# A change to a kernel

A Trainium2 kernel in Tile for eight cores. Each change is traced through the code before it is run; then its result is given, and at the end why.

## The inputs

From the reference program:

~~~python
kernel_name = 'mk_xattn_ffn_d1_seqx_r4_84614f'
~~~

The reference program's inputs, by name, type and shape, before any split over the cores:

~~~text
x: bfloat16 [8, 512, 512]
ctx_512: bfloat16 [8, 64, 128]
L0_xattn_Wq: bfloat16 [512, 512]
L0_xattn_Wkv_expand: bfloat16 [1024, 128]
L0_xattn_Wout: bfloat16 [512, 512]
L0_ffn_router_w: bfloat16 [8, 512]
L0_ffn_wg: bfloat16 [8, 512, 256]
L0_ffn_wu: bfloat16 [8, 512, 256]
L0_ffn_wd: bfloat16 [8, 256, 512]
L0_ffn_sg_w: bfloat16 [512, 256]
L0_ffn_sg_b: bfloat16 [256]
L0_ffn_su_w: bfloat16 [512, 256]
L0_ffn_su_b: bfloat16 [256]
L0_ffn_sd_w: bfloat16 [256, 512]
L0_ffn_sd_b: bfloat16 [512]
~~~

## The kernel

This version passes the check below.

~~~python
import concourse.bass as bass
import concourse.tile as tile
from concourse import mybir
from concourse.libnrt import PhysicalAddress, get_dma_mask_from_physical, logical_to_physical_core_id
from concourse.masks import make_identity
BF = mybir.dt.bfloat16
F32 = mybir.dt.float32
U32 = mybir.dt.uint32
ALU = mybir.AluOpType
ACT = mybir.ActivationFunctionType
AX = mybir.AxisListType
EXPERTS = 8
NEG = -1.0e30
def input_shard_spec():
    cores = ("core_a", "core_b", "hbm")
    return {"x": (cores, None, None), "ctx_512": (cores, None, None)}
def kernel(tc, ins, outs):
    nc = tc.nc
    ins = {k: v[:] for k, v in ins.items()}
    out = outs[0][:]
    ctxs = []
    def pool(cm):
        p = cm.__enter__()
        ctxs.append(cm)
        return p
    const = pool(tc.sbuf_pool(name="const", bufs=1))
    work = pool(tc.sbuf_pool(name="work", bufs=2))
    small = pool(tc.sbuf_pool(name="small", bufs=4))
    ps = pool(tc.psum_pool(name="ps", bufs=8))
    def bank(shape, dt=F32):
        return ps.tile(shape, dt, name="bank", tag="bank")
    xt = const.tile([128, 4, 512], BF, name="xt")
    ctxT = const.tile([128, 2, 64], BF, name="ctxT")
    wkvT = const.tile([128, 1, 1024], BF, name="wkvT")
    wqT = const.tile([128, 4, 512], BF, name="wqT", tag="wqT")
    woT = const.tile([128, 4, 512], BF, name="woT")
    for c in (0, 1):
        nc.sync.dma_start(out=xt[:, c, :], in_=ins["x"][0, c * 128:(c + 1) * 128, :])
    nc.sync.dma_start_transpose(out=wqT[:], in_=ins["L0_xattn_Wq"])
    nc.sync.dma_start_transpose(out=wkvT[:], in_=ins["L0_xattn_Wkv_expand"])
    nc.sync.dma_start_transpose(out=ctxT[:, 0:1, :], in_=ins["ctx_512"][0])
    for c in (2, 3):
        nc.sync.dma_start(out=xt[:, c, :], in_=ins["x"][0, c * 128:(c + 1) * 128, :])
    nc.sync.dma_start_transpose(out=woT[:], in_=ins["L0_xattn_Wout"])
    rw_n = const.tile([8, 512], BF, name="rw_n")
    nc.sync.dma_start(out=rw_n[:], in_=ins["L0_ffn_router_w"])
    NE = EXPERTS + 1
    wgA = const.tile([128, NE, 4, 256], BF, name="wgA")
    wuA = const.tile([128, NE, 4, 256], BF, name="wuA")
    wdA = const.tile([128, NE, 2, 512], BF, name="wdA")
    wg, wu, wd = ([w[:, e] for e in range(NE)] for w in (wgA, wuA, wdA))
    sgb = const.tile([128, 2], BF, name="sgb")
    sub = const.tile([128, 2], BF, name="sub")
    sdb = const.tile([128, 512], BF, name="sdb")
    for e in [8] + list(range(8)):
        g_s = ins["L0_ffn_sg_w"] if e == 8 else ins["L0_ffn_wg"][e]
        u_s = ins["L0_ffn_su_w"] if e == 8 else ins["L0_ffn_wu"][e]
        d_s = ins["L0_ffn_sd_w"] if e == 8 else ins["L0_ffn_wd"][e]
        nc.sync.dma_start(out=wg[e][:], in_=g_s.rearrange("(c p) i -> p c i", p=128))
        nc.sync.dma_start(out=wu[e][:], in_=u_s.rearrange("(c p) i -> p c i", p=128))
        nc.sync.dma_start(out=wd[e][:], in_=d_s.rearrange("(c p) h -> p c h", p=128))
        if e == 8:
            with nc.allow_non_contiguous_dma("bias columns"):
                nc.sync.dma_start(out=sgb[:], in_=ins["L0_ffn_sg_b"].rearrange("(c p) -> p c", p=128))
                nc.sync.dma_start(out=sub[:], in_=ins["L0_ffn_su_b"].rearrange("(c p) -> p c", p=128))
            nc.sync.dma_start(out=sdb[:], in_=ins["L0_ffn_sd_b"].rearrange("(a h) -> a h", a=1).to_broadcast([128, 512]))
    E = mybir.EngineType
    ctxs.append(tc.manual_schedule(engines={E.PE, E.Activation, E.DVE, E.Pool}))
    ctxs[-1].__enter__()
    ident = const.tile([128, 128], BF, name="ident")
    make_identity(nc, ident[:])
    half = const.tile([128, 1], F32, name="half")
    nc.gpsimd.memset(half[:], -0.5)
    junk = const.tile([128, 512], BF, name="junk")
    warm = const.tile([128, 512], BF, name="warm")
    nc.vector.memset(warm[:], 0.0)
    kbd = const.tile([128, 4, 4, 64], BF, name="kbd")
    nc.vector.memset(kbd[:], 0.0)
    vbd = const.tile([128, 8, 66], BF, name="vbd")
    nc.vector.memset(vbd[:], 0.0)
    mrow = const.tile([128, 512], BF, name="mrow")
    nc.vector.memset(mrow[:], 0.0)
    mask_t = const.tile([128, 8, 64], BF, name="mask_t")
    nc.gpsimd.memset(mask_t[:], 0.0)
    nc.gpsimd.affine_select(out=mask_t[:], in_=mask_t[:], compare_op=ALU.is_ge, fill=NEG, base=0,
                            pattern=[[0, 8], [-1, 64]], channel_multiplier=1)
    sel = const.tile([128, 8, 2, 64], BF, name="sel")
    nc.gpsimd.memset(sel[:], 0.0)
    nc.gpsimd.memset(vbd[0:64, :, 64:65], 1.0)
    nc.gpsimd.memset(vbd[64:128, :, 65:66], 1.0)
    def mm(o, l, r, start=True, stop=True):
        nc.tensor.matmul(o, lhsT=l, rhs=r, start=start, stop=stop)
    wb = bank([128, 512])
    for i in range(9):
        mm(wb[:], warm[:, 0:128], warm[:])
    def ln_stats(src):
        st = small.tile([128, 6], F32, name="st")
        nc.vector.bn_stats(out=st[:], in_=src)
        mv = small.tile([128, 2], F32, name="mv")
        nc.vector.bn_aggr(out=mv[:], in_=st[:])
        rs = small.tile([128, 1], F32, name="rs")
        nc.vector.tensor_scalar_add(rs[:], mv[:, 1:2], 1e-5)
        nc.gpsimd.tensor_tensor(out=rs[:], in0=rs[:], in1=half[:], op=ALU.pow)
        return mv, rs
    def ln_norm(src, dst, s):
        nc.vector.tensor_scalar(out=dst, in0=src, scalar1=s[0][:, 0:1], scalar2=s[1][:], op0=ALU.subtract, op1=ALU.mult)
    def ln_sum_act(src):
        sm = small.tile([128, 1], F32, name="sm")
        nc.scalar.activation(junk[:], src, ACT.Identity, accum_out=sm[:])
        nm = small.tile([128, 1], F32, name="nm")
        nc.gpsimd.tensor_scalar_mul(nm[:], sm[:], -1.0 / 512)
        return nm
    def ln_sq_act(src, nm):
        sq = small.tile([128, 1], F32, name="sq")
        nc.scalar.activation(junk[:], src, ACT.Square, bias=nm[:], accum_out=sq[:])
        nc.gpsimd.tensor_scalar(out=sq[:], in0=sq[:], scalar1=1.0 / 512, scalar2=1e-5, op0=ALU.mult, op1=ALU.add)
        nc.gpsimd.tensor_tensor(out=sq[:], in0=sq[:], in1=half[:], op=ALU.pow)
        return sq
    def ln_norm_act(src, dst, nm, rs):
        nb = small.tile([128, 1], F32, name="nb")
        nc.gpsimd.tensor_tensor(out=nb[:], in0=nm[:], in1=rs[:], op=ALU.mult)
        nc.scalar.activation(dst, src, ACT.Identity, bias=nb[:], scale=rs[:])
    def tpose(src, n=4):
        tp = bank([128, 4, 128], BF)
        for h in range(n):
            nc.tensor.transpose(tp[:, h, :], src(h), ident[:])
        return tp
    vec, act = nc.vector.tensor_copy, nc.scalar.copy
    SL, SP, NT = 56, 64, 96
    xhT = const.tile([128, 4, 512], BF, name="xhT")
    xh = [const.tile([128, 512], BF, name=f"xh{c}", tag=f"xh{c}") for c in range(4)]
    qT = const.tile([128, 4, 512], BF, name="qT", tag="qT")
    pT = const.tile([128, 8, 512], BF, name="pT", tag="pT")
    anT = const.tile([128, 4, 512], BF, name="anT")
    x1 = const.tile([128, 4, 512], F32, name="x1")
    x2 = const.tile([128, 4, 512], BF, name="x2")
    x2T = const.tile([128, 4, 512], BF, name="x2T")
    s1, s2, nmax, ans, opb, stb, shb, avb, scb, qpb, gub = ({} for _ in range(11))
    def xh_t(c, eng):
        tp = tpose(lambda h: xh[c][:, h * 128:(h + 1) * 128])
        eng(xhT[:, :, c * 128:(c + 1) * 128], tp[:])
    def xh_n(c):
        ln_norm(xt[:, c, :], xh[c][:], s1[c])
    def tk(hf):
        return slice(hf * 256, hf * 256 + 256)
    def q_part(hf, i, o):
        if o == 0:
            qpb[hf, i] = bank([128, 2, 256])
        oc = 2 * i + o
        for h in range(4):
            mm(qpb[hf, i][:, o, :], wqT[:, h, oc * 128:(oc + 1) * 128], xhT[:, h, tk(hf)], h == 0, h == 3)
    def q_out(hf, i, eng):
        eng(qT[:, 2 * i:2 * i + 2, tk(hf)], qpb.pop((hf, i))[:])
    def q_mm(hf, i, eng):
        q_part(hf, i, 0)
        q_part(hf, i, 1)
        q_out(hf, i, eng)
    def q_chunk(c, ocs, eng=None):
        if ocs[0] == 0:
            qpb[c] = bank([128, 4, 128])
        for oc in ocs:
            for h in range(4):
                mm(qpb[c][:, oc, :], wqT[:, h, oc * 128:(oc + 1) * 128], xhT[:, h, c * 128:(c + 1) * 128], h == 0, h == 3)
        if eng:
            eng(qT[:, :, c * 128:(c + 1) * 128], qpb.pop(c)[:])
    def scores(c, hf):
        if hf == 0:
            nmax[c] = small.tile([128, 16], BF, name="nmax")
        sp = bank([128, 8, 64])
        flat = sp[:].rearrange("p a b -> p (a b)")
        for o in range(2):
            oc = 2 * hf + o
            mm(flat[:, o * 256:(o + 1) * 256], qT[:, oc, c * 128:(c + 1) * 128],
               kbd[:, oc].rearrange("p a b -> p (a b)"), o == 0, (o == 1 and c > 0))
        if c == 0:
            mm(flat, ident[:], mask_t[:].rearrange("p a b -> p (a b)"), False, True)
        scb[c, hf] = sp
    def s_max(c, hf):
        sp = scb.pop((c, hf))
        nc.vector.tensor_reduce(out=nmax[c][:, 8 * hf:8 * hf + 8], in_=sp[:], axis=AX.X, op=ALU.max, negate=True)
    def nmax_t(hf, eng):
        tp = bank([16, 2, 128], BF)
        for j in range(2):
            nc.tensor.transpose(tp[:, j, :], nmax[2 * hf + j][:], ident[:])
        eng(mrow[0:16, tk(hf)], tp[:].rearrange("p a b -> p (a b)"))
    def st_main(hf, k):
        sp = stb[hf, k] = bank([128, 2, 256])
        for j in range(2):
            mm(sp[:, j, :], kbd[:, k, 2 * j:2 * j + 2, :].rearrange("p a b -> p (a b)"), qT[:, k, tk(hf)], j == 0, False)
    def st_fin(hf, k):
        sp = stb.pop((hf, k))
        for j in range(2):
            mm(sp[:, j, :], sel[:, 2 * k + j].rearrange("p a b -> p (a b)"), mrow[:, tk(hf)], False, j == 1)
        nc.scalar.activation(pT[:, 2 * k:2 * k + 2, tk(hf)], sp[:], ACT.Exp)
    def av_mm(c, hf):
        ap_ = avb[c, hf] = bank([128, 4, 66])
        for g in range(4):
            mm(ap_[:, g, :], pT[:, 4 * hf + g, c * 128:(c + 1) * 128], vbd[:, 4 * hf + g, :])
    def av_dv(c0, hf):
        rcs = [small.tile([128, 4, 2], F32, name="rc") for _ in range(2)]
        for j in range(2):
            nc.vector.reciprocal(rcs[j][:], avb[c0 + j, hf][:, :, 64:66])
        for j in range(2):
            an = small.tile([128, 4, 2, 32], BF, name="an")
            nc.vector.tensor_tensor(out=an[:], in0=avb.pop((c0 + j, hf))[:, :, 0:64].rearrange("p g (j d) -> p g j d", j=2),
                                    in1=rcs[j][:].unsqueeze(3).to_broadcast([128, 4, 2, 32]), op=ALU.mult)
            ans[c0 + j, hf] = an[:].rearrange("p g j d -> p (g j d)")
    def av(c0, hf):
        av_mm(c0, hf)
        av_mm(c0 + 1, hf)
        av_dv(c0, hf)
    def an_t(c, hf, eng):
        tp = bank([128, 2, 128], BF)
        for o in range(2):
            nc.tensor.transpose(tp[:, o, :], ans[c, hf][:, o * 128:(o + 1) * 128], ident[:])
        eng(anT[:, 2 * hf:2 * hf + 2, c * 128:(c + 1) * 128], tp[:])
    def o_mm(c):
        op_ = opb[c] = bank([128, 512])
        if c < 2:
            mm(op_[:], ident[:], xt[:, c, :], True, False)
        for o in range(4):
            mm(op_[:], anT[:, o, c * 128:(c + 1) * 128], woT[:, o, :], c >= 2 and o == 0, o == 3)
        if c >= 2:
            nc.vector.tensor_tensor(out=x1[:, c, :], in0=op_[:], in1=xt[:, c, :], op=ALU.add)
    def o_stats(c):
        s2[c] = ln_stats(opb[c][:] if c < 2 else x1[:, c, :])
    def o_norm(c):
        ln_norm(x1[:, c, :], x2[:, c, :], s2[c])
    def x1_copy(c):
        act(x1[:, c, :], opb[c][:])
    def x1_bias(c):
        nc.gpsimd.tensor_tensor(out=x1[:, c, :], in0=x1[:, c, :], in1=sdb[:], op=ALU.add)
    def x2_t(c, eng):
        tp = tpose(lambda h: x2[:, c, h * 128:(h + 1) * 128])
        eng(x2T[:, :, c * 128:(c + 1) * 128], tp[:])
    lpb, msk, comb, lgs = {}, {}, {}, {}
    def rout(hf):
        lpb[hf] = bank([128, 2, 8])
        for j in range(2):
            c = 2 * hf + j
            for h in range(4):
                mm(lpb[hf][:, j, :], x2T[:, h, c * 128:(c + 1) * 128], rwT[:, h, :], h == 0, h == 3)
    def top2(hf):
        lg = lpb[hf]
        top = small.tile([128, 2, 8], F32, name="top")
        idx = small.tile([128, 2, 8], U32, name="idx")
        for j in range(2):
            nc.vector.max(out=top[:, j, :], in_=lg[:, j, :])
        for j in range(2):
            nc.vector.max_index(out=idx[:, j, :], in_max=top[:, j, :], in_values=lg[:, j, :])
        m0 = small.tile([128, 2, 8], F32, name="m0")
        m1 = small.tile([128, 2, 8], F32, name="m1")
        msk[hf] = small.tile([128, 2, 8], BF, name="msk")
        comb[hf] = small.tile([128, 2, 8], BF, name="comb")
        i8 = iota8[:].unsqueeze(1).to_broadcast([128, 2, 8])
        nc.vector.tensor_tensor(out=m0[:], in0=i8, in1=idx[:, :, 0:1].to_broadcast([128, 2, 8]), op=ALU.is_equal)
        nc.vector.tensor_tensor(out=m1[:], in0=i8, in1=idx[:, :, 1:2].to_broadcast([128, 2, 8]), op=ALU.is_equal)
        nc.vector.tensor_tensor(out=msk[hf][:], in0=m0[:], in1=m1[:], op=ALU.add)
    posms = const.tile([128, 4, 8], BF, name="posms")
    P = [const.tile([128, SP, 8], BF, name=f"P{c}", tag=f"xh{c}") for c in range(4)]
    Wa = const.tile([128, 4, 2, 8, 32], BF, name="Wa")
    def prefix(hf):
        pp = bank([128, 24])
        mm(pp[:, 0:16], tri[:], msk[hf][:].rearrange("p c e -> p (c e)"), True, False)
        mm(pp[:, 16:24], triK[:], msk[hf][:, 1, :], False, False)
        mm(pp[:, 16:24], onesK[:], msk[hf][:, 0, :], False, True)
        nc.vector.scalar_tensor_tensor(out=posms[:, 2 * hf:2 * hf + 2, :], in0=msk[hf][:], scalar=-200.0,
                                       in1=pp[:, 0:16].rearrange("p (c e) -> p c e", c=2), op0=ALU.mult, op1=ALU.add)
        posm1 = posms[:, 2 * hf + 1, :]
        nc.vector.scalar_tensor_tensor(out=posm1, in0=pp[:, 16:24], scalar=-1024.0 * NT, in1=posm1, op0=ALU.add, op1=ALU.max)
    def onehot(c):
        nc.vector.tensor_tensor(out=P[c][:], in0=(iota_s, iota_r)[c % 2][:], in1=posms[:, c, :].unsqueeze(1).to_broadcast([128, SP, 8]),
                                op=ALU.is_equal)
    def combs(hf):
        nc.vector.tensor_tensor(out=comb[hf][:], in0=msk[hf][:], in1=lpb[hf][:], op=ALU.mult)
    def overs(hf):
        nc.vector.scalar_tensor_tensor(out=over[:, 2 * hf:2 * hf + 2, :], in0=posms[:, 2 * hf:2 * hf + 2, :],
                                       scalar=float(SL - 200), in1=msk[hf][:], op0=ALU.is_ge, op1=ALU.mult)
    def weigh(hf):
        for j in range(2):
            c = 2 * hf + j
            nc.gpsimd.tensor_tensor(out=Wa[:, c].rearrange("t w e s -> t w s e"), in0=P[c][:].rearrange("t (w s) e -> t w s e", w=2),
                                    in1=comb[hf][:, j, :].unsqueeze(1).unsqueeze(1).to_broadcast([128, 2, 32, 8]), op=ALU.mult)
    over = const.tile([128, 4, 8], BF, name="over")
    cover = const.tile([128, 8, 4], F32, name="cover")
    ones_c = const.tile([128, 1], BF, name="ones_c")
    flag = const.tile([1, 1], mybir.dt.int32, name="flag")
    def overflow_sum():
        fb = bank([1, 32])
        mm(fb[:], ones_c[:], over[:].rearrange("p c e -> p (c e)"))
        nc.vector.tensor_reduce(out=flag[:], in_=fb[:], axis=AX.X, op=ALU.max)
    def overflow_experts():
        _, (n,) = nc.values_load_multi_w_load_instructions(
            flag[0:1, 0:1], engines=(E.PE, E.Activation, E.DVE, E.Pool, E.SP), min_val=0, max_val=128, bass_reorder=False)
        with tc.If(n > 0):
            for hf in range(2):
                nc.vector.tensor_tensor(out=cover[:, :, 2 * hf:2 * hf + 2].rearrange("p e c -> p c e"),
                                        in0=over[:, 2 * hf:2 * hf + 2, :], in1=comb[hf][:], op=ALU.mult)
            hd = const.tile([128, 3, 512], BF, name="hd", tag="pT")
            with tc.For_i(0, EXPERTS, 1) as e:
                for ic in range(2):
                    gp = bank([128, 512])
                    up = bank([128, 512])
                    for b, w in ((gp, wgA), (up, wuA)):
                        for h in range(4):
                            mm(b[:], w[:, bass.ds(e, 1), h, ic * 128:(ic + 1) * 128].rearrange("p a i -> p (a i)"), x2T[:, h, :],
                               h == 0, h == 3)
                    nc.scalar.activation(hd[:, 2, :], gp[:], ACT.Silu)
                    nc.vector.tensor_tensor(out=hd[:, ic, :], in0=up[:], in1=hd[:, 2, :], op=ALU.mult)
                for c in range(4):
                    yb = bank([128, 512])
                    for ic in range(2):
                        mm(yb[:], hd[:, ic, c * 128:(c + 1) * 128],
                           wdA[:, bass.ds(e, 1), ic, :].rearrange("p a i -> p (a i)"), ic == 0, ic == 1)
                    nc.vector.scalar_tensor_tensor(out=x1[:, c, :], in0=yb[:],
                                                   scalar=cover[:, bass.ds(e, 1), c:c + 1].rearrange("p a c -> p (a c)"),
                                                   in1=x1[:, c, :], op0=ALU.mult, op1=ALU.add)
    sbf = const.tile([128, 4], F32, name="sbf")
    hs = const.tile([128, 2, 512], BF, name="hs")
    def sh_mm(hf, ic, parts=(0, 1)):
        if 0 in parts:
            shb[hf, ic] = bank([128, 2, 256])
        gp = shb[hf, ic]
        for b in parts:
            for h in range(4):
                mm(gp[:, b, :], (wg, wu)[b][8][:, h, ic * 128:(ic + 1) * 128], x2T[:, h, tk(hf)], h == 0, h == 3)
    def sh_act(hf, ic):
        gp = shb.pop((hf, ic))
        sg = work.tile([128, 256], BF, name="sgs")
        nc.scalar.activation(sg[:], gp[:, 0, :], ACT.Silu, bias=sbf[:, ic:ic + 1])
        nc.vector.scalar_tensor_tensor(out=hs[:, ic, tk(hf)], in0=gp[:, 1, :], scalar=sbf[:, 2 + ic:3 + ic], in1=sg[:],
                                       op0=ALU.add, op1=ALU.mult)
    XgT = [const.tile([128, 4, 8, NT], BF, name=f"XgT{h}") for h in range(2)]
    hT = [const.tile([128, 2, 8, NT], BF, name=f"hT{h}") for h in range(2)]
    WT = const.tile([128, 4, 4, 128], BF, name="WT", tag="qT")
    Y = const.tile([128, 2, 3, 2, 512], BF, name="Y")
    def dispatch(hf, eh, engs):
        es = slice(4 * eh, 4 * eh + 4)
        for h in range(4):
            bk = bank([128, 4, NT])
            for c, lo, hi in ((0, 0, SL), (1, NT - SL, SL), (1, SL, NT)):
                r0 = c * (NT - SP)
                if hi > lo:
                    mm(bk[:, :, lo:hi].rearrange("p e s -> p s e"), x2[:, 2 * hf + c, h * 128:(h + 1) * 128],
                       P[2 * hf + c][:, lo - r0:hi - r0, es], c == 0, hi == NT)
            engs[h](XgT[hf][:, h, es, :], bk[:])
    def gu_mm(hf, p, k):
        b, w = gub[hf, p, k] = bank([128, 2, 2, NT]), (wg, wu)[k]
        for j in range(2):
            for ic in range(2):
                for h in range(4):
                    mm(b[:, j, ic, :], w[2 * p + j][:, h, ic * 128:(ic + 1) * 128],
                       XgT[hf][:, h, 2 * p + j], h == 0, h == 3)
    def gu_act(hf, p):
        sg = work.tile([128, 2, 2, NT], BF, name="sg")
        nc.scalar.activation(sg[:], gub[hf, p, 0][0][:], ACT.Silu)
        nc.vector.tensor_tensor(out=hT[hf][:, :, 2 * p:2 * p + 2, :].rearrange("q i j n -> q j i n"),
                                in0=gub[hf, p, 1][0][:], in1=sg[:], op=ALU.mult)
    def gate_up(hf, p):
        gu_mm(hf, p, 0)
        gu_mm(hf, p, 1)
        gu_act(hf, p)
    def down(hf, k, q, eng, lo=0, hi=512):
        yb = bank([128, hi - lo])
        for ic in range(2):
            for j in range(4):
                mm(yb[32 * j:32 * j + 32, :], hT[hf][:, ic, 4 * q + j, 32 * k:32 * k + 32], wd[4 * q + j][:, ic, lo:hi], ic == 0, ic == 1)
        eng(Y[:, hf, k, q, lo:hi], yb[:])
    def w_t(c, eng):
        tp = bank([128, 4, 128], BF)
        for i in range(4):
            nc.tensor.transpose(tp[:, i, :], Wa[:, c, i // 2, 4 * (i % 2):4 * (i % 2) + 4, :].rearrange("t e s -> t (e s)"), ident[:])
        eng(WT[:, c], tp[:])
    pieces = [(0, 0, 512), (1, 0, 512), (2, 0, 256), (3, 0, 256), (2, 256, 512), (3, 256, 512)]
    res = [const.tile([128, hi - lo], BF, name=f"res{i}") for i, (c, lo, hi) in enumerate(pieces)]
    obs = {}
    def comb_grp(i, g, stop=False):
        c, lo, hi = pieces[i]
        mm(obs[i][:], WT[:, c, g, :], Y[:, c // 2, c % 2 + g // 2, g % 2, lo:hi], False, stop)
    def comb_a(i):
        c, lo, hi = pieces[i]
        obs[i] = bank([128, hi - lo])
        for ic in range(2):
            mm(obs[i][:], hs[:, ic, c * 128:(c + 1) * 128], wd[8][:, ic, lo:hi], ic == 0, False)
        for g in range(3):
            comb_grp(i, g)
    def comb_b(i):
        c, lo, hi = pieces[i]
        comb_grp(i, 3, True)
        nc.vector.tensor_tensor(out=res[i][:], in0=obs[i][:], in1=x1[:, c, lo:hi], op=ALU.add)
    s1[0] = ln_stats(xt[:, 0, :])
    s1[1] = ln_stats(xt[:, 1, :])
    nc.gpsimd.memset(sel[0:16], 1.0)
    nc.gpsimd.affine_select(out=sel[0:16], in_=sel[0:16], compare_op=ALU.is_equal, fill=0.0, base=0,
                            pattern=[[-2, 8], [-1, 2], [0, 64]], channel_multiplier=1)
    nc.gpsimd.affine_select(out=sel[64:128], in_=sel[64:128], compare_op=ALU.is_ge, fill=NEG, base=0,
                            pattern=[[0, 8], [0, 2], [-1, 64]], channel_multiplier=1)
    nc.gpsimd.tensor_copy(mrow[64:128, 0:64], ident[64:128, 64:128])
    xh_n(0)
    xh_n(1)
    nc.gpsimd.tensor_copy(ctxT[:, 1, :], ctxT[:, 0, :])
    xh_t(0, act)
    xh_t(1, vec)
    q_chunk(0, (0, 1))
    kp = bank([128, 4, 64])
    for c in range(4):
        mm(kp[:, c, :], wkvT[:, 0, c * 128:(c + 1) * 128], ctxT[:, 0, :])
    for j in range(4):
        nc.scalar.mul(kbd[32 * j:32 * j + 32, :, j, :], kp[32 * j:32 * j + 32, :, :], float(32 ** -0.5))
    q_chunk(0, (2, 3), vec)
    q_chunk(1, (0, 1, 2, 3), act)
    s1[2] = ln_stats(xt[:, 2, :])
    nm3 = ln_sum_act(xt[:, 3, :])
    nm2 = small.tile([128, 1], F32, name="nm")
    nc.gpsimd.tensor_scalar_mul(nm2[:], s1[2][0][:, 0:1], -1.0)
    ln_norm_act(xt[:, 2, :], xh[2][:], nm2, s1[2][1])
    for hf in range(2):
        scores(0, hf)
        s_max(0, hf)
    rs3 = ln_sq_act(xt[:, 3, :], nm3)
    for hf in range(2):
        scores(1, hf)
        s_max(1, hf)
    iota8 = const.tile([128, 8], F32, name="iota8")
    nc.gpsimd.iota(iota8[:], pattern=[[1, 8]], base=0, channel_multiplier=0, allow_small_or_imprecise_dtypes=True)
    tri = const.tile([128, 128], BF, name="tri")
    nc.gpsimd.memset(tri[:], 1.0)
    nc.gpsimd.affine_select(out=tri[:], in_=tri[:], compare_op=ALU.is_ge, fill=0.0, base=-1,
                            pattern=[[1, 128]], channel_multiplier=-1)
    iota_s = const.tile([128, SP, 8], BF, name="iota_s")
    nc.gpsimd.iota(iota_s[:], pattern=[[1, SP], [0, 8]], base=-200, channel_multiplier=0,
                   allow_small_or_imprecise_dtypes=True)
    nc.gpsimd.memset(iota_s[:, SL:, :], -250.0)
    iota_r = const.tile([128, SP, 8], BF, name="iota_r")
    nc.gpsimd.iota(iota_r[:], pattern=[[-1, SP], [0, 8]], base=SP - 1 - 200, channel_multiplier=0,
                   allow_small_or_imprecise_dtypes=True)
    nc.gpsimd.memset(iota_r[:, 0:SP - SL, :], -250.0)
    triK = const.tile([128, 128], BF, name="triK")
    nc.gpsimd.tensor_scalar_mul(triK[:], tri[:], 1024.0)
    onesK = const.tile([128, 128], BF, name="onesK")
    nc.gpsimd.memset(onesK[:], 1024.0)
    nc.gpsimd.memset(ones_c[:], 1.0)
    nc.gpsimd.tensor_copy(sbf[:, 0:2], sgb[:])
    nc.gpsimd.tensor_copy(sbf[:, 2:4], sub[:])
    vp = bank([128, 512])
    mm(vp[:], ctxT[:].rearrange("p a b -> p (a b)"), wkvT[:, 0, 512:1024])
    st_main(0, 0)
    st_main(0, 1)
    xh_t(2, act)
    st_main(0, 2)
    nmax_t(0, vec)
    vv = vp[:].rearrange("p (g j d) -> p g j d", g=8, j=2)
    for j in range(2):
        vec(vbd[64 * j:64 * j + 64, :, 32 * j:32 * j + 32], vv[64 * j:64 * j + 64, :, j, :])
    st_main(0, 3)
    nc.vector.tensor_scalar(out=xh[3][:], in0=xt[:, 3, :], scalar1=nm3[:], scalar2=rs3[:], op0=ALU.add, op1=ALU.mult)
    for k in range(4):
        st_fin(0, k)
    xh_t(3, vec)
    av(0, 0)
    q_part(1, 0, 0)
    av(0, 1)
    q_part(1, 0, 1)
    q_out(1, 0, act)
    an_t(0, 0, act)
    an_t(1, 0, act)
    an_t(0, 1, vec)
    an_t(1, 1, act)
    scores(2, 0)
    scores(3, 0)
    s_max(2, 0)
    s_max(3, 0)
    o_mm(0)
    o_stats(0)
    x1_copy(0)
    o_mm(1)
    o_stats(1)
    x1_copy(1)
    q_mm(1, 1, act)
    o_norm(0)
    o_norm(1)
    st_main(1, 0)
    st_main(1, 1)
    rwT = const.tile([128, 4, 8], BF, name="rwT")
    tpr = bank([128, 4, 8], BF)
    for h in range(4):
        nc.tensor.transpose(tpr[:, h, :], rw_n[:, h * 128:(h + 1) * 128], ident[0:8, 0:8])
    x2_t(0, act)
    scores(2, 1)
    nc.vector.tensor_copy(rwT[:], tpr[:])
    s_max(2, 1)
    x2_t(1, act)
    scores(3, 1)
    s_max(3, 1)
    st_main(1, 2)
    st_main(1, 3)
    nmax_t(1, act)
    rout(0)
    top2(0)
    sh_mm(0, 0, (0,))
    st_fin(1, 0)
    st_fin(1, 1)
    prefix(0)
    st_fin(1, 2)
    st_fin(1, 3)
    onehot(0)
    onehot(1)
    combs(0)
    weigh(0)
    sh_mm(0, 0, (1,))
    dispatch(0, 0, (vec, vec, act, act))
    av_mm(2, 0)
    av_mm(3, 0)
    dispatch(0, 1, (vec, act, vec, act))
    av_dv(2, 0)
    dsilu = small.tile([128, 1], F32, name="dsilu")
    nc.scalar.activation(dsilu[:], half[:], ACT.Silu)
    gu_mm(0, 0, 0)
    av_mm(2, 1)
    av_mm(3, 1)
    av_dv(2, 1)
    gu_mm(0, 0, 1)
    for hf in range(2):
        an_t(2, hf, act)
        an_t(3, hf, act)
    gu_act(0, 0)
    sh_act(0, 0)
    sh_mm(0, 1)
    o_mm(2)
    o_stats(2)
    o_mm(3)
    o_norm(2)
    o_stats(3)
    gu_mm(0, 1, 0)
    gu_mm(0, 1, 1)
    o_norm(3)
    gu_act(0, 1)
    gu_mm(0, 2, 0)
    x2_t(2, act)
    sh_act(0, 1)
    gu_mm(0, 2, 1)
    gu_act(0, 2)
    gu_mm(0, 3, 0)
    x2_t(3, act)
    gu_mm(0, 3, 1)
    rout(1)
    top2(1)
    overs(0)
    sh_mm(1, 0)
    prefix(1)
    onehot(2)
    onehot(3)
    gu_act(0, 3)
    combs(1)
    overs(1)
    x1_bias(0)
    x1_bias(1)
    weigh(1)
    x1_bias(2)
    x1_bias(3)
    sh_mm(1, 1)
    w_t(0, act)
    sh_act(1, 0)
    sh_act(1, 1)
    overflow_sum()
    dispatch(1, 0, (act, vec, act, vec))
    down(0, 0, 0, act)
    down(0, 1, 0, vec)
    down(0, 2, 0, act)
    down(0, 0, 1, vec)
    dispatch(1, 1, (act, vec, act, vec))
    down(0, 1, 1, act)
    down(0, 2, 1, vec)
    w_t(1, vec)
    overflow_experts()
    gate_up(1, 0)
    comb_a(0)
    comb_b(0)
    comb_a(1)
    comb_b(1)
    gate_up(1, 1)
    w_t(2, act)
    gate_up(1, 2)
    w_t(3, vec)
    gate_up(1, 3)
    for k in range(3):
        down(1, k, 0, (act, vec, act)[k], 0, 256)
    down(1, 0, 1, vec, 0, 256)
    down(1, 1, 1, act, 0, 256)
    comb_a(2)
    comb_b(2)
    down(1, 2, 1, act, 0, 256)
    comb_a(3)
    comb_b(3)
    for k in range(2):
        down(1, k, 0, act, 256, 512)
        down(1, k, 1, vec, 256, 512)
    comb_a(4)
    comb_b(4)
    down(1, 2, 0, act, 256, 512)
    down(1, 2, 1, vec, 256, 512)
    comb_a(5)
    comb_b(5)
    recv = [const.tile([128, 7, hi - lo], BF, name=f"recv{i}") for i, (c, lo, hi) in enumerate(pieces)]
    NP = len(pieces)
    with tc.collective(replica_groups=[list(range(8))], shared_outs=[r[:] for r in recv], sems=NP + 1) as cc:
        for arm in tc.SwitchCoreId([mybir.EngineType.Pool, mybir.EngineType.SP], n=128):
            rank = arm.logical % 8
            root = arm.logical - rank
            dst = logical_to_physical_core_id(root, arm.node_id_4)
            if rank == 0:
                cc.wait_entry_barrier(synchronizes=[recv[0][:]])
                total = 0
                for r in range(1, 8):
                    src = logical_to_physical_core_id(root + r, arm.node_id_4)
                    total += get_dma_mask_from_physical(src, int(arm) % 128).bit_count()
                for i, (c, lo, hi) in enumerate(pieces):
                    nc.sync.dma_start(out=out[0, c * 128:(c + 1) * 128, lo:hi], in_=res[i][:])
                    cc.wait_inc(cc.sems[i], total, acquire=[recv[i][:]])
                    nc.sync.dma_start(out=out[1:8, c * 128:(c + 1) * 128, lo:hi].rearrange("r p h -> p r h"), in_=recv[i][:])
            else:
                pa = PhysicalAddress.from_phys(dst, node_id=arm.node_id_4)
                mask = get_dma_mask_from_physical(int(arm) % 128, dst)
                for i in range(NP):
                    cc.remote_dma(recv[i][:, rank - 1, :], res[i][:], remote_sem=cc.sems[i], local_sem=cc.sems[NP], pid=pa.pnc,
                                  routing_id=pa.rid, dma_engine_mask=mask)
                cc.wait_inc(cc.sems[NP], NP * mask.bit_count(), acquire_for_writing=[r[:] for r in res], block_collective=True)
    for cm in reversed(ctxs):
        cm.__exit__(None, None, None)
~~~

## The check

Each version is built for the chip and then run in the instruction-level simulator with its race detector on. The run must end, and the outputs must be finite and agree with the reference within bounds. A version can fail by a data race, a semaphore race, a deadlock, NaN or inf, wrong values, a read of memory that it has not written, or a refusal by the build. The simulator fills memory that was never written with NaN and refuses most reads of bytes that still belong to an earlier tile. Tile gives a tile its slot at its first write; tiles of one tag take their slots in the order in which the code first writes them, while other ready work may be reordered; a deadlock over slots is found when the kernel is built.

## Change 1, to the kernel above

~~~diff
--- before.py
+++ after.py
@@ -93,9 +93,12 @@
     wb = bank([128, 512])
     for i in range(9):
         mm(wb[:], warm[:, 0:128], warm[:])
-    def ln_stats(src):
+    def ln_bn(src):
         st = small.tile([128, 6], F32, name="st")
         nc.vector.bn_stats(out=st[:], in_=src)
+        return st
+    def ln_stats(src, st=None):
+        st = st or ln_bn(src)
         mv = small.tile([128, 2], F32, name="mv")
         nc.vector.bn_aggr(out=mv[:], in_=st[:])
         rs = small.tile([128, 1], F32, name="rs")
@@ -297,10 +300,10 @@
                 nc.vector.tensor_tensor(out=cover[:, :, 2 * hf:2 * hf + 2].rearrange("p e c -> p c e"),
                                         in0=over[:, 2 * hf:2 * hf + 2, :], in1=comb[hf][:], op=ALU.mult)
             hd = const.tile([128, 3, 512], BF, name="hd", tag="pT")
+            gp = bank([128, 512])
+            up = bank([128, 512])
             with tc.For_i(0, EXPERTS, 1) as e:
                 for ic in range(2):
-                    gp = bank([128, 512])
-                    up = bank([128, 512])
                     for b, w in ((gp, wgA), (up, wuA)):
                         for h in range(4):
                             mm(b[:], w[:, bass.ds(e, 1), h, ic * 128:(ic + 1) * 128].rearrange("p a i -> p (a i)"), x2T[:, h, :],
@@ -308,7 +311,7 @@
                     nc.scalar.activation(hd[:, 2, :], gp[:], ACT.Silu)
                     nc.vector.tensor_tensor(out=hd[:, ic, :], in0=up[:], in1=hd[:, 2, :], op=ALU.mult)
                 for c in range(4):
-                    yb = bank([128, 512])
+                    yb = (gp, up)[c % 2]
                     for ic in range(2):
                         mm(yb[:], hd[:, ic, c * 128:(c + 1) * 128],
                            wdA[:, bass.ds(e, 1), ic, :].rearrange("p a i -> p (a i)"), ic == 0, ic == 1)
@@ -361,11 +364,15 @@
         gu_mm(hf, p, 1)
         gu_act(hf, p)
     def down(hf, k, q, eng, lo=0, hi=512):
+        down_y(hf, k, q, eng, lo, hi, down_mm(hf, k, q, lo, hi))
+    def down_y(hf, k, q, eng, lo, hi, yb):
+        eng(Y[:, hf, k, q, lo:hi], yb[:])
+    def down_mm(hf, k, q, lo=0, hi=512):
         yb = bank([128, hi - lo])
         for ic in range(2):
             for j in range(4):
                 mm(yb[32 * j:32 * j + 32, :], hT[hf][:, ic, 4 * q + j, 32 * k:32 * k + 32], wd[4 * q + j][:, ic, lo:hi], ic == 0, ic == 1)
-        eng(Y[:, hf, k, q, lo:hi], yb[:])
+        return yb
     def w_t(c, eng):
         tp = bank([128, 4, 128], BF)
         for i in range(4):
@@ -389,19 +396,21 @@
         comb_grp(i, 3, True)
         nc.vector.tensor_tensor(out=res[i][:], in0=obs[i][:], in1=x1[:, c, lo:hi], op=ALU.add)
     s1[0] = ln_stats(xt[:, 0, :])
-    s1[1] = ln_stats(xt[:, 1, :])
+    st1 = ln_bn(xt[:, 1, :])
+    xh_n(0)
+    s1[1] = ln_stats(xt[:, 1, :], st1)
     nc.gpsimd.memset(sel[0:16], 1.0)
     nc.gpsimd.affine_select(out=sel[0:16], in_=sel[0:16], compare_op=ALU.is_equal, fill=0.0, base=0,
                             pattern=[[-2, 8], [-1, 2], [0, 64]], channel_multiplier=1)
     nc.gpsimd.affine_select(out=sel[64:128], in_=sel[64:128], compare_op=ALU.is_ge, fill=NEG, base=0,
                             pattern=[[0, 8], [0, 2], [-1, 64]], channel_multiplier=1)
     nc.gpsimd.tensor_copy(mrow[64:128, 0:64], ident[64:128, 64:128])
-    xh_n(0)
+    xh_t(0, vec)
     xh_n(1)
     nc.gpsimd.tensor_copy(ctxT[:, 1, :], ctxT[:, 0, :])
-    xh_t(0, act)
+    q_chunk(0, (0,))
     xh_t(1, vec)
-    q_chunk(0, (0, 1))
+    q_chunk(0, (1,))
     kp = bank([128, 4, 64])
     for c in range(4):
         mm(kp[:, c, :], wkvT[:, 0, c * 128:(c + 1) * 128], ctxT[:, 0, :])
@@ -446,13 +455,13 @@
     mm(vp[:], ctxT[:].rearrange("p a b -> p (a b)"), wkvT[:, 0, 512:1024])
     st_main(0, 0)
     st_main(0, 1)
+    st_main(0, 2)
+    st_main(0, 3)
+    nmax_t(0, vec)
     xh_t(2, act)
-    st_main(0, 2)
-    nmax_t(0, vec)
     vv = vp[:].rearrange("p (g j d) -> p g j d", g=8, j=2)
     for j in range(2):
         vec(vbd[64 * j:64 * j + 64, :, 32 * j:32 * j + 32], vv[64 * j:64 * j + 64, :, j, :])
-    st_main(0, 3)
     nc.vector.tensor_scalar(out=xh[3][:], in0=xt[:, 3, :], scalar1=nm3[:], scalar2=rs3[:], op0=ALU.add, op1=ALU.mult)
     for k in range(4):
         st_fin(0, k)
@@ -545,12 +554,12 @@
     gu_mm(0, 3, 1)
     rout(1)
     top2(1)
+    gu_act(0, 3)
     overs(0)
     sh_mm(1, 0)
     prefix(1)
     onehot(2)
     onehot(3)
-    gu_act(0, 3)
     combs(1)
     overs(1)
     x1_bias(0)
@@ -569,10 +578,12 @@
     down(0, 2, 0, act)
     down(0, 0, 1, vec)
     dispatch(1, 1, (act, vec, act, vec))
-    down(0, 1, 1, act)
-    down(0, 2, 1, vec)
     w_t(1, vec)
+    y11 = down_mm(0, 1, 1)
+    y21 = down_mm(0, 2, 1)
     overflow_experts()
+    down_y(0, 1, 1, act, 0, 512, y11)
+    down_y(0, 2, 1, vec, 0, 512, y21)
     gate_up(1, 0)
     comb_a(0)
     comb_b(0)
~~~

### Trace

1. The hunks, in order.
 - `ln_stats` splits into `ln_bn` (tag "st") plus the rest, with `st = st or ln_bn(src)`.
 - In `overflow_experts`, `gp` and `up` move out of `For_i`, and `yb` becomes `(gp, up)[c % 2]` (tag "bank").
 - `down` splits into `down_mm` (PE) and `down_y` (evacuation into `Y`).
 - At the start, `xh_n(0)` comes between the two halves of chunk 1's statistics. `xh_t(0, vec)` replaces `xh_t(0, act)`, and `q_chunk(0, (0, 1))` splits around `xh_t(1, vec)`.
 - All four `st_main(0, k)` precede `nmax_t(0, vec)`, and `xh_t(2, act)` follows it.
 - `gu_act(0, 3)` moves up, right after `top2(1)`.
 - `w_t(1, vec)` moves ahead of the last two down products of half 0, whose evacuations now follow `overflow_experts()`.

2. Statistics. `st1 = ln_bn(xt[:, 1, :])` writes the second "st" tile, and `ln_stats(..., st1)` reads that same tile with `bn_aggr`. Calls without a second argument see `None` and make their own tile. `st1` is an ordinary object returned by `small.tile`; nothing printed makes it false. Were it false, `bn_stats` would simply run again on the same source, with the same value. "st" has 4 slots, and each is read by its `bn_aggr` soon after being written.

3. Can `xh_n(0)` stall DVE for ever? DVE order is: bn_stats 0, aggr 0, add 0, bn_stats 1, `xh_n(0)`, aggr 1, add 1. `xh_n(0)` needs Pool's `pow` on rs 0, which needs only add 0 and `half`, both issued earlier. Pool's `pow` on rs 1 follows in Pool order and needs add 1, which comes after `xh_n(0)`. No cycle arises. The `mv` and `rs` tiles of chunks 0 and 1 take 2 of 4 slots each.

4. `xh_t(0, vec)`: PE transposes `xh[0]` after `xh_n(0)`, and DVE copies a BF PSUM bank to `xhT[:, :, 0:128]`. VectorE reads of PSUM are legal for any dtype, and `xh_t(1, vec)` has the same form. DVE then does `xh_n(1)`, whose inputs do not depend on later PE work.

5. `q_chunk(0, (0,))` satisfies `ocs[0] == 0` and allocates `qpb[0]`. `(1,)` reuses it, `(2, 3)` reuses it, and `vec` pops it. Does `xh_t(1)` in the middle harm the accumulation? It writes another bank of the tag. Column block 0 has finished its h = 0..3 chain before block 1's first matmul sets the start flag. Per the Trainium skill's PSUM page that flag clears bits over the whole bank but not data, so finished block 0 keeps its sums.

6. Bank count around the `st_main` move. The four score banks of chunks 0 and 1 were read by `s_max` earlier in DVE order, and `qpb` and `kp` are evacuated. Live tiles: `vp` 1, `stb` 4, the `nmax_t` result 1, `xh_t(2)` 1, for a total of 7 of 8. The `nmax_t` copy on DVE, the `xh_t(2)` copy on ACT and the two `vbd` copies need nothing from `st_fin`. Then `xh_t(3)` asks for a bank after the four exps have been issued, and PE's `st_fin` matmuls precede it. No slot cycle forms.

7. Does `st_fin` still see its data? `sel` and `mrow` are read there, and `mrow[0:16, tk(0)]` is written by `nmax_t(0, vec)` before it. The `stb` groups stay open while other banks are written. Each has one start flag at j == 0, and the j = 1 columns find cleared bits and overwrite. The transposes of `nmax_t` and `xh_t(2)` clear bits only in their own banks.

8. `gu_act(0, 3)` early. Its inputs `gub[0, 3, 0]` and `[0, 3, 1]` come from `gu_mm` calls printed above `rout(1)`. "sg" has two slots; the tile two back, from `gu_act(0, 1)`, was consumed by an earlier DVE multiply. ACT runs silu before DVE's multiply needs it. Two banks free up sooner, before `sh_mm(1, 0)` and `prefix(1)`.

9. `y11` and `y21`. `down_mm(0, 1, 1)` and `down_mm(0, 2, 1)` write 512 fp32 columns each, one bank. They stay live across the `If`. Who reads `Y[0, 1, 1]` and `Y[0, 2, 1]`? For i = 0, c = 0: `comb_a` uses (k, q) = (0,0), (0,1), (1,0) and `comb_b` uses (1,1). For c = 1: (1,0), (1,1), (2,0), then (2,1). Both `down_y` calls precede `gate_up(1, 0)` and these reads, under the same slices `0:512`. The arguments `down_y(hf, k, q, eng, lo, hi, yb)` match at both call sites and inside `down`.

10. Bank pressure inside the `If`. Live on entry: `y11` and `y21`. `fb`, `dispatch(1, 1)` and `w_t(1)` have evacuations issued before the branch. The loop now needs only `gp` and `up`, so 4 of 8 are used. The previous body wrote 2·2 + 4 = 8 bank tiles per trip; with two pinned across the branch that would be tight, which is what the hoist answers. After the branch, `down_y` releases the two pinned banks before much new demand. With rotating slots, numbering `y11` as n, `gate_up(1, 0)` takes n+4 and n+5, `comb_a(0)` n+6, `comb_a(1)` n+7; only `gate_up(1, 1)` returns to n, by then evacuated.

11. Loop values. Trip e = 0, ic = 0: PE fills `gp` and `up`, ACT reads `gp` into `hd[:, 2]`, DVE reads `up` into `hd[:, 0]`. ic = 1: PE's overwrite of `gp` is a write after ACT's read, and of `up` after DVE's read; Tile records both on the same tile. c = 0: the matmul into `gp` needs `hd[:, 1]` at its second ic, and its first write must follow ACT's read of `gp`. c = 1 writes `up` after DVE's multiply. c = 2 rewrites `gp` after DVE's add into `x1[:, 0]`, and c = 3 rewrites `up` after the add into `x1[:, 1]`. Every chain begins with start at its first matmul, so no stale sums enter. Trips 1 to 7 follow the back edge, by default a drain and an all-engine barrier, so the last reads of `gp` and `up` precede the next writes.

12. Is a tile made outside the loop and first written inside it a new kind of lifetime? `hd` already has that shape: made in the `If`, first written in the loop. Unlike `hd`, `gp` and `up` have successors in their tag, so their release must serve code after the branch. The printed lines show all their accessors inside the `If`. If the branch is skipped they are never written, and nothing after it reads them. No failing line appears.

13. `w_t(1, vec)` moved: it reads `Wa[:, 1]` from `weigh(0)`, long done, and `WT[:, 1]` is first read in `comb_a(1)`. No further concern.

14. Weighing: no fault was reached. The riskiest new access is the pair `y11`/`y21` held across the `If` beside the hoisted `gp`/`up`. It is closed by the count of 4 of 8 banks and by `down_y(0, 1, 1, act, 0, 512, y11)` and its twin coming before the first `comb_a`. The residual doubt is slot release across the branch. The forecast is a pass.

Verdict before the run: it passes the check (chance of passing: 84 in 100).

### Result

The version passed the check.

## Why change 1 passed

A near version deadlocked:

~~~text
concourse.bass_interp.DeadlockException: Deadlock detected!
Tile bank_1132 (needed by I-1116, BassTileConditionalBlock from kernel.py::298) is waiting for a slot of tag 'bank' (without tag= or offset=, a tile's tag is its name) of pool 'ps' (bufs=8); only 1 of that tag's slots is held (by bank_1096), but this control-flow block can't start until as many are free as its body uses.
If the tiles on a line above must be live at the same time, raise bufs= for their tag or give some of them another tag.
Core 0, ins I-1173, InstMatmult from kernel.py::92 deadlocked waiting for instruction I-1169, InstMatmult from kernel.py::92 to start in instruction I-1173
[cut]
~~~

From that version to this one:

~~~diff
--- before.py
+++ after.py
@@ -301,8 +301,8 @@
                                         in0=over[:, 2 * hf:2 * hf + 2, :], in1=comb[hf][:], op=ALU.mult)
             hd = const.tile([128, 3, 512], BF, name="hd", tag="pT")
+            gp = bank([128, 512])
+            up = bank([128, 512])
             with tc.For_i(0, EXPERTS, 1) as e:
                 for ic in range(2):
-                    gp = bank([128, 512])
-                    up = bank([128, 512])
                     for b, w in ((gp, wgA), (up, wuA)):
                         for h in range(4):
@@ -312,5 +312,5 @@
                     nc.vector.tensor_tensor(out=hd[:, ic, :], in0=up[:], in1=hd[:, 2, :], op=ALU.mult)
                 for c in range(4):
-                    yb = bank([128, 512])
+                    yb = (gp, up)[c % 2]
                     for ic in range(2):
                         mm(yb[:], hd[:, ic, c * 128:(c + 1) * 128],
@@ -365,9 +365,13 @@
         gu_act(hf, p)
     def down(hf, k, q, eng, lo=0, hi=512):
+        down_y(hf, k, q, eng, lo, hi, down_mm(hf, k, q, lo, hi))
+    def down_y(hf, k, q, eng, lo, hi, yb):
+        eng(Y[:, hf, k, q, lo:hi], yb[:])
+    def down_mm(hf, k, q, lo=0, hi=512):
         yb = bank([128, hi - lo])
         for ic in range(2):
             for j in range(4):
                 mm(yb[32 * j:32 * j + 32, :], hT[hf][:, ic, 4 * q + j, 32 * k:32 * k + 32], wd[4 * q + j][:, ic, lo:hi], ic == 0, ic == 1)
-        eng(Y[:, hf, k, q, lo:hi], yb[:])
+        return yb
     def w_t(c, eng):
         tp = bank([128, 4, 128], BF)
@@ -575,10 +579,12 @@
     down(0, 0, 1, vec)
     dispatch(1, 1, (act, vec, act, vec))
-    down(0, 1, 1, act)
-    down(0, 2, 1, vec)
     w_t(1, vec)
+    y11 = down_mm(0, 1, 1)
+    y21 = down_mm(0, 2, 1)
+    overflow_experts()
+    down_y(0, 1, 1, act, 0, 512, y11)
+    down_y(0, 2, 1, vec, 0, 512, y21)
+    gate_up(1, 0)
     comb_a(0)
-    overflow_experts()
-    gate_up(1, 0)
     comb_b(0)
     comb_a(1)
~~~

The place most easily broken is the boundary of the `If` in `overflow_experts`. `y11` and `y21` each pin a slot of tag 'bank' across it, because `down_y(0, 1, 1, act, 0, 512, y11)` and its twin are issued only after the branch.

The deciding rule comes from the message: the control-flow block "can't start until as many are free as its body uses". Here the body uses two tiles, `gp` and `up`, since `yb = (gp, up)[c % 2]` makes no new one. With 2 of the 8 slots pinned, 6 are free.

The near version made `gp` and `up` in both `ic` passes and a `yb` for each `c`: 2·2 + 4 = 8 tiles. Its `comb_a(0)` stood before `overflow_experts()` and its `comb_b(0)` after. The message says one slot is held, by bank_1096, which is likely `obs[0]`. That leaves 7 free; the message does not print the body's need, likely 8. The release lay behind the waiting block, so neither could proceed.

The original passing kernel has the same 8-tile body. It was protected because `comb_a(0)` came after `overflow_experts()` and every earlier bank's evacuation was issued before it. Shrinking the body is what matters here: 8 tiles with `y11` and `y21` pinned would face only 6 free slots (not run). Moving `comb_a(0)` back behind the branch adds margin but is not needed for the slots once the body uses two: with `obs[0]` held as well, 3 pinned plus 2 would still be 5 of 8 (not run).

On a chip. No chip run of this version is shown, and a pass in the simulator leaves that open.

The trace in hindsight. The forecast was right. Step 10 decided it, with 2 pinned plus 2 in the body, 4 of 8 slots, and step 9 showed the delayed `Y` writes still precede their first reads. One phrase in step 10 falls short: with the previous body and two pinned banks it "would be tight". By the message's rule it could not start: 8 tiles needed, 6 slots free. Its other counts hold on recount. Its slot numbering n to n+7 assumed rotating slots, which is a guess that the finding does not need. Step 12's doubt about tiles made outside the loop and first written inside it, and the closing doubt about slot release across the branch, are settled for the build by this pass.

To carry over. When a change holds a PSUM tile across a Tile `If`, add the tiles of that tag held across it to those that the block's body makes, and compare the sum with `bufs`, since the block starts only when enough slots are free for its whole body.
